# A change to a kernel

A Trainium2 kernel in raw Bass. Each change is traced through the code before it is run; then its result is given, and at the end why.

## The inputs

The reference program's inputs, by name, type and shape:

~~~text
x: float32 [2, 512, 1024]
ctx_4096: float32 [2, 1024, 1024]
L0_xattn_x1_scale: float32 [1]
L0_xattn_x1_zp: float32 [1]
L0_xattn_x2_scale: float32 [1]
L0_xattn_x2_zp: float32 [1]
L0_ffn_gate_w: float32 [1025, 3]
L0_ffn_gate_b: float32 [3]
L0_ffn_w1: float32 [3, 1024, 1024]
L0_ffn_b1: float32 [3, 1024]
L0_ffn_w2: float32 [3, 1024, 1024]
L0_ffn_b2: float32 [3, 1024]
~~~

## The kernel

This version passes the check below. Parts that the changes do not touch are left out, as marked.

~~~python
from contextlib import ExitStack
import concourse.bass as bass
from concourse import mybir
B, S, D = 2, 512, 1024
KC = 1024
P = 128
NE = 3
TOP_K = 2
VISION = int(S * 0.3)
LN_EPS = 1e-5
QC = 128.0
TT = S // P
KT = D // P
H = D // 2
PAIRS = B * TOP_K
UNITS = 4
CH = 4
RAW = 8
CTXN = B * KT
ALU = mybir.AluOpType
ACT = mybir.ActivationFunctionType
AX = mybir.AxisListType
F32 = mybir.dt.float32
F32R = mybir.dt.float32r
BF16 = mybir.dt.bfloat16
U8 = mybir.dt.uint8
I32 = mybir.dt.int32
EXPERT_ACT = [ACT.Tanh, ACT.Gelu, ACT.Silu]
def build(nc, x, ctx_in, s1, z1, s2, z2, gate_w, gate_b, w1, b1, w2, b2, out):
    x_v = x.rearrange("b (t p) d -> (b t) p d", p=P)
    out_v = out.rearrange("b (t p) d -> (b t) p d", p=P)
    ctx_v = ctx_in.rearrange("b (k p) n -> (b k) p n", p=P)
    w1_v = w1.rearrange("e (k p) n -> p (e k) n", p=P)
    w2_v = w2.rearrange("e (k p) n -> p (e k) n", p=P)
    b1_v = b1.rearrange("e (f p) -> (e f) p", p=P)
    with ExitStack() as st:
        at = [(nc.sbuf_base + 63) // 64 * 64]
        def sb(name, shape, dt, offset=None):
            size = {F32: 4, F32R: 4, I32: 4, BF16: 2, U8: 1}[dt]
            for n in shape[1:]:
                size *= n
            here = at[0] if offset is None else offset
            if offset is None:
                at[0] += (size + 31) // 32 * 32
            return nc.alloc_sbuf_tensor_at(name, shape, dt, offset=here)
        def sem(name):
            return st.enter_context(nc.semaphore(name))
# ... lines 48 to 54 left out
        xres = sb("xres", [P, B * TT, D], F32)
# ... lines 56 to 60 left out
        hbuf = sb("hbuf", [P, 2, D], F32)
# ... lines 62 to 66 left out
        q1T = []
# ... lines 68 to 70 left out
        q1u = sb("q1u", [P, 2, D], U8, o); o += 2 * D
        ctxu = sb("ctxu", [P, 2, D], U8, o); o += 2 * D
        ybuf = sb("ybuf", [P, 2, D], F32, o); o += 2 * D * 4
        ident = sb("ident", [P, P], F32)
# ... lines 75 to 78 left out
        gw = sb("gw", [P, KT, 4], F32)
        gw_hi = sb("gw_hi", [P, KT, 4], F32R)
        gw_lo = sb("gw_lo", [P, KT, 4], F32R)
        gw_last = sb("gw_last", [P, NE], F32)
        gb = sb("gb", [P, NE], F32)
        b1n = sb("b1n", [NE * KT, P], F32)
        b1T = sb("b1T", [P, NE * KT], F32)
        qp = sb("qp", [P, 4], F32)
        qc = sb("qc", [P, 8], F32)
        inv1, inv2, s12, d1, d2, c1, cd, kd = (qc[:, i:i + 1] for i in range(8))
# ... lines 89 to 107 left out
        ps = st.enter_context(nc.psum_tensor("ps", [P, 8, 512], F32))
        x_in = [sem(f"x_in{i}") for i in range(B * TT)]
        raw_in = [sem(f"raw_in{i}") for i in range(RAW)]
        small_in = sem("small_in")
        b2_in = sem("b2_in")
        raw_done = sem("raw_done")
        const_ready = sem("const_ready")
        qc_ready = sem("qc_ready")
        gw_ready = sem("gw_ready")
# ... lines 117 to 119 left out
        scales_in = sem("scales_in")
# ... lines 121 to 123 left out
        norm1_done = sem("norm1_done")
        q1u_ready = sem("q1u_ready")
        q1_ready = sem("q1_ready")
        q1T_ps = sem("q1T_ps")
        q1T_ready = sem("q1T_ready")
        ctxq_ready = sem("ctxq_ready")
        attn_done = sem("attn_done")
        rterm_ready = sem("rterm_ready")
        col_ready = sem("col_ready")
        xcol_ready = sem("xcol_ready")
        y_ready = sem("y_ready")
# ... lines 135 to 145 left out
        sel_ready = sem("sel_ready")
        b1T_ps = sem("b1T_ps")
        b1T_ready = sem("b1T_ready")
        w_hi_ready = sem("w_hi_ready")
        g1_done = sem("g1_done")
        act_ready = sem("act_ready")
        act_lo_ready = sem("act_lo_ready")
        g2_done = sem("g2_done")
        y2_done = sem("y2_done")
        b2_used = sem("b2_used")
        out_done = sem("out_done")
        SMALL = 4
        def raw_chunk(n):
            return raw[:, n, :].rearrange("p (k n) -> p k n", k=2)
        block = st.enter_context(nc.Block())
        @block.sync
        def _(sp):
            with nc.allow_non_contiguous_dma(reason="scales, on every partition"):
                for i, a in enumerate((s1, z1, s2, z2)):
                    sp.dma_start(qp[:, i:i + 1], a.to_broadcast([P, 1])).then_inc(scales_in, 16)
            for b in range(B):
                for t in range(TT):
                    sp.dma_start(xres[:, b * TT + t, :], x_v[b * TT + t]).then_inc(x_in[b * TT + t], 16)
            for c in range(CTXN):
                if c >= RAW:
                    sp.wait_ge(raw_done, c - RAW + 1)
                sp.dma_start(raw[:, c % RAW, :], ctx_v[c]).then_inc(raw_in[c % RAW], 16)
            with sp.Fori(0, PAIRS) as p:
                sp.wait_ge(sel_ready, p + 1)
                e = sp.value_load(expert[0:1, bass.ds(p, 1)], min_val=0, max_val=NE - 1)
                for j in range(UNITS):
                    w_v = w1_v if j < 2 else w2_v
                    for g in range(CH):
                        n = CH * j + g
                        sp.wait_ge(raw_done, p * (UNITS * CH) + (CTXN + n - RAW + 1))
                        sp.dma_start(raw_chunk(n % RAW),
                                     w_v[:, bass.ds(e * KT + 2 * g, 2), (j % 2) * H:(j % 2 + 1) * H],
                                     ).then_inc(raw_in[n % RAW], 16)
                        if n == RAW:
                          sp.dma_start(b2row, b2[bass.ds(e, 1), :].to_broadcast([P, D])).then_inc(b2_in, 16)
        @block.gpsimd
        def _(pool):
            nc.gpsimd.memset(ones[:], 1.0).then_inc(const_ready, 1)
            nc.gpsimd.memset(ones_b[:], 1.0).then_inc(const_ready, 1)
            nc.gpsimd.memset(gw[:], 0.0).then_inc(const_ready, 1)
            pool.wait_ge(const_ready, 3)
            nc.gpsimd.affine_select(out=ident[:], in_=ones[:], compare_op=ALU.is_equal, fill=0.0, base=0,
                                    pattern=[[-1, P]], channel_multiplier=1).then_inc(const_ready, 1)
            nc.gpsimd.affine_select(out=ident_b[:], in_=ones_b[:], compare_op=ALU.is_equal, fill=0.0, base=0,
                                    pattern=[[-1, P]], channel_multiplier=1).then_inc(const_ready, 1)
            nc.gpsimd.affine_select(out=vis_text[:, 0, :], in_=ones[:, 0:TT], compare_op=ALU.is_ge, fill=0.0,
                                    base=VISION - 1, pattern=[[-P, TT]], channel_multiplier=-1
                                    ).then_inc(const_ready, 1)
            nc.gpsimd.affine_select(out=vis_text[:, 1, :], in_=ones[:, 0:TT], compare_op=ALU.is_ge, fill=0.0,
                                    base=-VISION, pattern=[[P, TT]], channel_multiplier=1
                                    ).then_inc(const_ready, 1)
            def centre_ctx(c):
                pool.wait_ge(raw_done, c + 1)
                nc.gpsimd.tensor_scalar(ctxq[c // KT][:, c % KT, :], ctxu[:, c % 2, :], -QC, 1.0,
                                        ALU.add, ALU.mult).then_inc(ctxq_ready, 1)
            def centre_q1(i):
                pool.wait_ge(q1u_ready, i + 1)
                if i >= 2:
                    pool.wait_ge(q1T_ps, i - 1)
                nc.gpsimd.tensor_scalar(q1[:, i % 2, :], q1u[:, i % 2, :], -QC, 1.0,
                                        ALU.add, ALU.mult).then_inc(q1_ready, 1)
            def add_column_term(b, t):
                if t == 0:
                    pool.wait_ge(col_ready, 2 * b + 2)
                pool.wait_ge(norm1_done, b * TT + t + 1)
                xt = xres[:, b * TT + t, :]
                nc.gpsimd.tensor_tensor(xt, xt, scratch[:].rearrange("p a n -> p (a n)"), ALU.add
                                        ).then_inc(xcol_ready, 1)
            for t in range(TT):
                centre_q1(t)
            for k in range(TT):
                centre_ctx(k)
            for t in range(TT):
                centre_q1(TT + t)
                centre_ctx(TT + t)
            add_column_term(0, 0)
            add_column_term(0, 1)
            centre_ctx(KT)
            add_column_term(0, 2)
            centre_ctx(KT + 1)
            add_column_term(0, 3)
            for k in range(2, KT):
                centre_ctx(KT + k)
            for t in range(TT):
                add_column_term(1, t)
            for b in range(B):
                for m in range(2 * TT):
                    pool.wait_ge(y2_done, (TOP_K * b + TOP_K - 1) * 2 * TT + m + 1)
                    t, c = b * TT + m % TT, (m // TT) * H
                    pool.dma_start(out_v[t, :, c:c + H], xres[:, t, c:c + H]).then_inc(out_done, 16)
            pool.wait_ge(out_done, 16 * B * 2 * TT)
        @block.scalar
        def _(act):
            with nc.allow_non_contiguous_dma(reason="small operands"):
                act.wait_ge(const_ready, 3)
                act.dma_start(gw[:, :, 0:NE], gate_w[0:D, :].rearrange("(k p) e -> p k e", p=P)
                              ).then_inc(small_in, 16)
                act.dma_start(gw_last[:], gate_w[D:D + 1, :].to_broadcast([P, NE])).then_inc(small_in, 16)
                act.dma_start(gb[:], gate_b.rearrange("(a e) -> a e", a=1).to_broadcast([P, NE])
                              ).then_inc(small_in, 16)
                act.dma_start(b1n[:], b1_v).then_inc(small_in, 16)
            def sqrt_var(i):
                act.wait_ge(var_ready, i)
                nc.scalar.activation(std[:], var[:], ACT.Sqrt).then_inc(std_ready, 1)
            def quant_ctx(c):
                act.wait_ge(raw_in[c % RAW], 16 * (c // RAW + 1))
                if c >= 2:
                    act.wait_ge(ctxq_ready, c - 1)
                nc.scalar.activation(ctxu[:, c % 2, :], raw[:, c % RAW, :], ACT.Identity,
                                     bias=qp[:, 3:4], scale=inv2).then_inc(raw_done, 1)
            def quant_q1(i):
                act.wait_ge(norm1_done, i + 1)
                if i >= 2:
                    act.wait_ge(q1_ready, i - 1)
                nc.scalar.activation(q1u[:, i % 2, :], hbuf[:, i % 2, :], ACT.Identity,
                                     bias=qp[:, 1:2], scale=inv1).then_inc(q1u_ready, 1)
            def col_term(b):
                act.wait_ge(attn_done, 5 * b + 3)
                if b:
                    act.wait_ge(xcol_ready, b * TT)
                    act.wait_ge(abs_ready, b * TT)
                for c in range(2):
                    nc.scalar.activation(scratch[:, c, :], ps[:, 4 + c, :], ACT.Copy, scale=c1
                                         ).then_inc(col_ready, 1)
            def attn_out(b, t):
                if t == 0:
                    act.wait_ge(rterm_ready, b + 1)
                act.wait_ge(attn_done, 5 * b + (t + 1 if t < 2 else t + 2))
                i = b * TT + t
                if i >= 2:
                    act.wait_ge(x1_ready, i - 1)
                for c in range(2):
                    nc.scalar.activation(ybuf[:, t % 2, c * H:(c + 1) * H], ps[:, 2 * (t % 2) + c, :],
                                         ACT.Identity, bias=rterm[:, i:i + 1], scale=s12).then_inc(y_ready, 1)
            def split_h(b, t):
                i = b * TT + t
                act.wait_ge(h_ready, i + 1)
                if i:
                    act.wait_ge(abs_ready, i)
                nc.scalar.activation(scratch[:].rearrange("p a n -> p (a n)"), hbuf[:, t % 2, :], ACT.Abs,
                                     accum_out=absum[:, i:i + 1]).then_inc(abs_ready, 1)
                act.wait_ge(hT_ps, i + 1)
                for c in range(2):
                    nc.scalar.activation(hT_hi[:, 4 * c:4 * c + 4, t * P:(t + 1) * P],
                                         ps[:, 4 + 2 * (t % 2) + c, :].rearrange("p (k s) -> p k s", k=4),
                                         ACT.Copy).then_inc(hT_hi_ready, 1)
            def gate_logits(b):
                act.wait_ge(logitT_ps, b + 1)
                nc.scalar.activation(lgT, ps[0:4, 0, :], ACT.Copy).then_inc(logitT_ready, 1)
            def gate_exp(b):
                act.wait_ge(exp_in, b + 1)
                nc.scalar.activation(ex[:], lg[:], ACT.Exp).then_inc(exp_ready, 1)
            nc.scalar.preload_act_table(ACT.Sqrt)
            act.wait_ge(qc_ready, 1)
            sqrt_var(1)
            for t in range(TT):
                quant_q1(t)
            for k in range(TT):
                if k == 2:
                    sqrt_var(2)
                quant_ctx(k)
            for t in range(TT):
                quant_q1(TT + t)
                quant_ctx(TT + t)
            col_term(0)
            for t in range(TT):
                attn_out(0, t)
                quant_ctx(KT + t)
            for k in range(TT, KT):
                quant_ctx(KT + k)
            sqrt_var(3)
            for t in range(TT):
                split_h(0, t)
            gate_logits(0)
            gate_exp(0)
            def w_hi_chunk(n_of_p, p, n):
                u, g = n // CH, n % CH
                act.wait_ge(raw_in[n % RAW], p * (16 * UNITS * CH // RAW) + 16 * (CTXN // RAW + n // RAW + 1))
                if g == 0 and n_of_p is not None:
                    act.wait_ge(*n_of_p)
                nc.scalar.activation(w_hi[u % 2][:, 2 * g:2 * g + 2, :], raw_chunk(n % RAW), ACT.Copy
                                     ).then_inc(w_hi_ready, 1)
            for g in range(CH):
                w_hi_chunk(None, 0, g)
            col_term(1)
            for t in range(TT):
# ... lines 337 to 371 left out
        def _(dve):
            steps = [0]
            def then(ins):
                steps[0] += 1
                ins.then_inc(dve_step, 1)
                dve.wait_ge(dve_step, steps[0])
            V = nc.vector
            def tile_stats(b, t, src):
                for c in range(2):
                    last = V.bn_stats(bn[:, t, c, :], src[:, c * H:(c + 1) * H])
                then(last)
                then(V.bn_aggr(mv[:, t, :], bn[:, t].rearrange("p a s -> p (a s)")))
            def var_out():
                V.tensor_scalar(var[:], mv[:, :, 1], LN_EPS, None, ALU.add).then_inc(var_ready, 1)
            def rsqrt(i):
                dve.wait_ge(std_ready, i)
                then(V.reciprocal(rt[:, 0, :], std[:]))
                then(V.tensor_tensor(rt[:, 1, :], rt[:, 0, :], var[:], ALU.mult))
                then(V.tensor_tensor(rt[:, 2, :], rt[:, 1, :], rt[:, 0, :], ALU.mult))
                then(V.tensor_scalar(rt[:, 1, :], rt[:, 2, :], -0.5, 1.5, ALU.mult, ALU.add))
                then(V.tensor_tensor(rstd[:], rt[:, 1, :], rt[:, 0, :], ALU.mult))
            def norm(b, t, src):
                return V.tensor_scalar(hbuf[:, t % 2, :], src, mv[:, t, 0:1], rstd[:, t:t + 1],
                                       ALU.subtract, ALU.mult)
            def x_stats(b, t):
                dve.wait_ge(x_in[b * TT + t], 16)
                tile_stats(b, t, xres[:, b * TT + t, :])
            def norm_x(i):
                if i >= 2:
                    dve.wait_ge(q1u_ready, i - 1)
                norm(i // TT, i % TT, xres[:, i, :]).then_inc(norm1_done, 1)
            def load_q1T(i):
                b, t = i // TT, i % TT
                dve.wait_ge(q1T_ps, i + 1)
                V.tensor_copy(q1T[b][:, :, t * P:(t + 1) * P],
                              ps[:, 6, :].bitcast(BF16).rearrange("p (k s) -> p k s", k=KT)
                              ).then_inc(q1T_ready, 1)
            def row_term(b):
                a = b * TT
                dve.wait_ge(rowsum_ps, b + 1)
                then(V.tensor_scalar(rterm[:, a:a + TT], ps[:, 7, a:a + TT], d2, cd, ALU.mult, ALU.add))
                V.tensor_scalar(rterm[:, a:a + TT], rterm[:, a:a + TT], s12, None, ALU.mult
                                ).then_inc(rterm_ready, 1)
            def attn_add(b, t):
                i = b * TT + t
                dve.wait_ge(y_ready, 2 * i + 2)
                dve.wait_ge(xcol_ready, i + 1)
                V.tensor_tensor(xres[:, i, :], ybuf[:, t % 2, :], xres[:, i, :], ALU.add).then_inc(x1_ready, 1)
                dve.wait_ge(x1_ready, i + 1)
                tile_stats(b, t, xres[:, i, :])
            def h_tile(b, t):
                i = b * TT + t
                if t >= 2:
                    dve.wait_ge(hT_ps, i - 1)
                    dve.wait_ge(abs_ready, i - 1)
                norm(b, t, xres[:, i, :]).then_inc(h_ready, 1)
            def h_lo(b, t):
                i = b * TT + t
                for c in range(2):
                    dve.wait_ge(hT_hi_ready, 2 * i + c + 1)
                    V.tensor_tensor(hT_lo[:, 4 * c:4 * c + 4, t * P:(t + 1) * P],
                                    ps[:, 4 + 2 * (t % 2) + c, :].rearrange("p (k s) -> p k s", k=4),
                                    hT_hi[:, 4 * c:4 * c + 4, t * P:(t + 1) * P].bitcast(F32),
                                    ALU.subtract).then_inc(hT_lo_ready, 1)
            def choose(b):
                dve.wait_ge(abs_ready, (b + 1) * TT)
                ab = absum[:, b * TT:(b + 1) * TT]
                V.tensor_tensor(vt[:, 0, :], vis_text[:, 0, :], ab, ALU.mult).then_inc(vt_ready, 1)
                V.tensor_tensor(vt[:, 1, :], vis_text[:, 1, :], ab, ALU.mult).then_inc(vt_ready, 1)
                dve.wait_ge(ratio_ps, b + 1)
                then(V.tensor_reduce(vts[:], ps[:, 1, 0:2 * TT].rearrange("p (a t) -> p a t", a=2), AX.X, ALU.add))
                then(V.tensor_scalar(ratio[:, 0:1], vts[:, 0:1], 1.0 / (VISION * D), 1e-8, ALU.mult, ALU.add))
                then(V.reciprocal(ratio[:, 1:2], ratio[:, 0:1]))
                then(V.tensor_scalar(ratio[:, 2:3], vts[:, 1:2], 1.0 / ((S - VISION) * D), ratio[:, 1:2],
                                     ALU.mult, ALU.mult))
                then(V.scalar_tensor_tensor(out=gbias[:], in0=gw_last[:], scalar=ratio[:, 2:3], in1=gb[:],
                                            op0=ALU.mult, op1=ALU.add))
                dve.wait_ge(logit_ps, b + 1)
                lps = ps[:, 4, 0:4 * TT].rearrange("p (t e) -> p e t", e=4)
                for e in range(NE):
                    last = V.tensor_scalar(sc[:, e, :], lps[:, e, :], gbias[:, e:e + 1], None, ALU.add)
                then(last)
                top, low, mid, a, c = (sel[:, i, :] for i in range(5))
                then(V.tensor_tensor(a, sc[:, 0, :], sc[:, 1, :], ALU.max))
                then(V.tensor_tensor(top, a, sc[:, 2, :], ALU.max))
                for e in range(NE):
                    last = V.tensor_tensor(lg[:, e, :], sc[:, e, :], top, ALU.subtract)
                last.then_inc(exp_in, 1)
                dve.wait_ge(exp_ready, b + 1)
                then(V.tensor_tensor(a, ex[:, 0, :], ex[:, 1, :], ALU.add))
                then(V.tensor_tensor(c, a, ex[:, 2, :], ALU.add))
                then(V.reciprocal(a, c))
                for e in range(NE):
                    last = V.tensor_tensor(sc[:, e, :], ex[:, e, :], a, ALU.mult)
                then(last)
                V.tensor_tensor(a, sc[:, 0, :], sc[:, 1, :], ALU.max)
                then(V.tensor_tensor(c, sc[:, 0, :], sc[:, 1, :], ALU.min))
                V.tensor_tensor(top, a, sc[:, 2, :], ALU.max)
                V.tensor_tensor(low, c, sc[:, 2, :], ALU.min)
                then(V.tensor_tensor(a, a, sc[:, 2, :], ALU.min))
                then(V.tensor_tensor(mid, a, c, ALU.max))
                one = lambda i: pick[0:1, i:i + 1]
                s0 = lambda e: sc[0:1, e, 0:1]
                V.tensor_tensor(one(0), s0(0), top[0:1, 0:1], ALU.is_ge)
                V.tensor_tensor(one(1), s0(1), top[0:1, 0:1], ALU.is_ge)
                V.tensor_tensor(one(2), s0(1), low[0:1, 0:1], ALU.is_le)
                then(V.tensor_tensor(one(3), s0(2), low[0:1, 0:1], ALU.is_le))
                V.tensor_scalar(one(0), one(0), -1.0, 1.0, ALU.mult, ALU.add)
                V.tensor_scalar(one(1), one(1), -1.0, 2.0, ALU.mult, ALU.add)
                then(V.tensor_scalar(one(4), one(2), -1.0, 2.0, ALU.mult, ALU.add))
                then(V.tensor_tensor(one(5), one(0), one(1), ALU.mult))
                then(V.scalar_tensor_tensor(out=one(6), in0=one(4), scalar=one(3), in1=one(2),
                                            op0=ALU.mult, op1=ALU.add))
                then(V.tensor_tensor(one(7), one(5), one(6), ALU.add))
                V.tensor_copy(expert[0:1, 2 * b:2 * b + 1], one(5)).then_inc(sel_ready, 1)
                V.tensor_scalar(expert[0:1, 2 * b + 1:2 * b + 2], one(7), -1.0, 3.0, ALU.mult, ALU.add
                                ).then_inc(sel_ready, 1)
                then(V.tensor_tensor(a, top, mid, ALU.add))
                then(V.tensor_scalar(c, a, 1e-8, None, ALU.add))
                then(V.reciprocal(a, c))
                V.tensor_tensor(gate[:, 8 * b:8 * b + 4], top, a, ALU.mult)
                then(V.tensor_tensor(gate[:, 8 * b + 4:8 * b + 8], mid, a, ALU.mult))
            def w_lo_chunk(p, n):
                u, g = n // CH, n % CH
                dve.wait_ge(w_hi_ready, p * (UNITS * CH) + n + 1)
                V.tensor_tensor(w_lo[u % 2][:, 2 * g:2 * g + 2, :], raw_chunk(n % RAW),
                                w_hi[u % 2][:, 2 * g:2 * g + 2, :].bitcast(F32), ALU.subtract
                                ).then_inc(raw_done, 1)
            dve.wait_ge(scales_in, 16 * 4)
            V.reciprocal(inv1, qp[:, 0:1])
            V.reciprocal(inv2, qp[:, 2:3])
            V.tensor_tensor(s12, qp[:, 0:1], qp[:, 2:3], ALU.mult)
            V.tensor_scalar(d1, qp[:, 1:2], -1.0, QC, ALU.mult, ALU.add)
            then(V.tensor_scalar(d2, qp[:, 3:4], -1.0, QC, ALU.mult, ALU.add))
            V.tensor_tensor(c1, s12, d1, ALU.mult)
            then(V.tensor_scalar(kd, d1, float(KC), None, ALU.mult))
            V.tensor_tensor(cd, kd, d2, ALU.mult).then_inc(qc_ready, 1)
            for t in range(TT):
                x_stats(0, t)
            var_out()
            rsqrt(1)
            norm_x(0)
            norm_x(1)
            dve.wait_ge(b1T_ps, 1)
            V.tensor_copy(b1T[:], ps[:, 0, 0:NE * KT]).then_inc(b1T_ready, 1)
            dve.wait_ge(small_in, 16 * SMALL)
            then(V.tensor_copy(gw_hi[:], gw[:]))
            V.tensor_tensor(gw_lo[:], gw[:], gw_hi[:].bitcast(F32), ALU.subtract).then_inc(gw_ready, 1)
            norm_x(2)
            norm_x(3)
            load_q1T(0)
            x_stats(1, 0)
            load_q1T(1)
            x_stats(1, 1)
            load_q1T(2)
            x_stats(1, 2)
            load_q1T(3)
            x_stats(1, 3)
            var_out()
            rsqrt(2)
            norm_x(4)
            norm_x(5)
            row_term(0)
            norm_x(6)
            load_q1T(4)
            norm_x(7)
            load_q1T(5)
            load_q1T(6)
            load_q1T(7)
            for t in range(TT):
                attn_add(0, t)
            var_out()
            rsqrt(3)
            row_term(1)
            h_tile(0, 0)
            for t in range(TT):
                if t + 1 < TT:
                    h_tile(0, t + 1)
                h_lo(0, t)
            choose(0)
            for g in range(CH):
                w_lo_chunk(0, g)
            for t in range(TT):
                attn_add(1, t)
            var_out()
            rsqrt(4)
            with dve.Fori(0, B) as b:
                for s in range(TOP_K):
                    p = b * TOP_K + s
                    for f in range(KT):
                        dve.wait_ge(act_ready, p * KT + f + 1)
                        V.tensor_tensor(act_lo[:, f, :], scratch[:, f % 2, :], act_hi[:, f, :].bitcast(F32),
                                        ALU.subtract).then_inc(act_lo_ready, 1)
                        w_lo_chunk(p, CH * (f // TT + 1) + f % TT)
                        if f >= TT:
                            t = f - TT
                            if t == 0:
                                dve.wait_ge(b2_in, p * 16 + 16)
                                dve.wait_ge(act_lo_ready, p * KT + f)
                            xt = xres[:, bass.ds(b * TT + t, 1), :].rearrange("p a n -> p (a n)")
                            V.scalar_tensor_tensor(out=xt, in0=b2row, scalar=gate[:, bass.ds(p * TT + t, 1)],
                                                   in1=xt, op0=ALU.mult, op1=ALU.add).then_inc(b2_used, 1)
                    dve.wait_ge(b2_used, p * TT + TT)
                    def result(m):
                        dve.wait_ge(g2_done, p * KT + m + 1)
                        c = (m // TT) * H
                        xt = xres[:, bass.ds(b * TT + m % TT, 1), c:c + H].rearrange("p a n -> p (a n)")
                        V.scalar_tensor_tensor(out=xt, in0=ps[:, 2 + m % 2, :],
                                               scalar=gate[:, bass.ds(p * TT + m % TT, 1)],
                                               in1=xt, op0=ALU.mult, op1=ALU.add).then_inc(y2_done, 1)
                    for g in range(CH):
                        w_lo_chunk(p, CH * 3 + g)
                    if s == 0:
                        for m in range(TT):
                            result(m)
                        for g in range(CH):
                            w_lo_chunk(p, CH * 4 + g)
                            result(TT + g)
                    else:
                        with dve.If(b == 0):
                            h_tile(1, 0)
                            h_tile(1, 1)
                        result(0)
                        with dve.If(b == 0):
                            h_tile(1, 2)
                            h_lo(1, 0)
                            h_tile(1, 3)
                            h_lo(1, 1)
                        result(1)
                        with dve.If(b == 0):
                            h_lo(1, 2)
                            h_lo(1, 3)
                        result(2)
                        with dve.If(b == 0):
                            choose(1)
                        result(3)
                        for g in range(CH):
                            with dve.If(b == 0):
                                w_lo_chunk(1, CH * 4 + g)
                            result(TT + g)
        @block.tensor
        def _(pe):
            T = nc.tensor
            def transpose_q1(i):
                pe.wait_ge(q1_ready, i + 1)
                if i:
                    pe.wait_ge(q1T_ready, i)
                bank = ps[:, 6, :].bitcast(BF16)
                for k in range(KT):
                    last = T.transpose(bank[:, k * P:(k + 1) * P], q1[:, i % 2, k * P:(k + 1) * P], ident_b[:])
                last.then_inc(q1T_ps, 1)
            def row_sums(b):
                pe.wait_ge(q1T_ready, b * TT + TT)
                for t in range(TT):
                    for k in range(KT):
                        last = T.matmul(ps[:, 7, b * TT + t:b * TT + t + 1], q1T[b][:, k, t * P:(t + 1) * P],
                                        ones_b[:, 0:1], start=k == 0, stop=k == KT - 1)
                last.then_inc(rowsum_ps, 1)
            def attention(b):
                for k in range(KT):
                    pe.wait_ge(ctxq_ready, b * KT + k + 1)
                    for t in range(2):
                        for c in range(2):
                            last = T.matmul(ps[:, 2 * t + c, :], q1T[b][:, k, t * P:(t + 1) * P],
                                            ctxq[b][:, k, c * H:(c + 1) * H], start=k == 0, stop=k == KT - 1)
                        if k == KT - 1:
                            last.then_inc(attn_done, 1)
                    for c in range(2):
                        last = T.matmul(ps[:, 4 + c, :], ones_b[:], ctxq[b][:, k, c * H:(c + 1) * H],
                                        start=k == 0, stop=k == KT - 1)
                    if k == KT - 1:
                        last.then_inc(attn_done, 1)
                    if b == 0 and k >= TT:
                        transpose_q1(k)
                for t in range(2, TT):
                    pe.wait_ge(y_ready, 2 * (b * TT + t - 1))
                    for k in range(KT):
                        for c in range(2):
                            last = T.matmul(ps[:, 2 * (t % 2) + c, :], q1T[b][:, k, t * P:(t + 1) * P],
                                            ctxq[b][:, k, c * H:(c + 1) * H], start=k == 0, stop=k == KT - 1)
                    last.then_inc(attn_done, 1)
            def transpose_h(b, t):
                i = b * TT + t
                pe.wait_ge(h_ready, i + 1)
                if t >= 2:
                    pe.wait_ge(hT_lo_ready, 2 * (i - 1))
                for k in range(KT):
                    last = T.transpose(ps[:, 4 + 2 * (t % 2) + k // 4, (k % 4) * P:(k % 4 + 1) * P],
                                       hbuf[:, t % 2, k * P:(k + 1) * P], ident[:])
                last.then_inc(hT_ps, 1)
            def gate_product(b, t):
                pe.wait_ge(hT_lo_ready, 2 * (b * TT + t) + 2)
                tok = slice(t * P, (t + 1) * P)
                n = 0
                for k in range(KT):
                    for g, h in ((gw_hi, hT_hi), (gw_lo, hT_hi), (gw_hi, hT_lo)):
                        last = T.matmul(ps[0:4, 0, tok], g[:, k, :], h[:, k, tok],
                                        start=n == 0, stop=n == 3 * KT - 1)
                        n += 1
                if t == TT - 1:
                    last.then_inc(logitT_ps, 1)
            def gate_turn(b):
                pe.wait_ge(vt_ready, 2 * b + 2)
                T.matmul(ps[:, 1, 0:2 * TT], ones[:], vt[:].rearrange("p a t -> p (a t)"), start=True, stop=True
                         ).then_inc(ratio_ps, 1)
                pe.wait_ge(logitT_ready, b + 1)
                for t in range(TT):
                    last = T.transpose(ps[:, 4, 4 * t:4 * t + 4], lgT[:, t * P:(t + 1) * P], ident[0:4, 0:4])
                last.then_inc(logit_ps, 1)
            pe.wait_ge(const_ready, 7)
            pe.wait_ge(small_in, 16 * SMALL)
            T.transpose(ps[:, 0, 0:NE * KT], b1n[:], ident[0:NE * KT, 0:NE * KT]).then_inc(b1T_ps, 1)
            for t in range(TT):
                transpose_q1(t)
            row_sums(0)
            pe.wait_ge(b1T_ready, 1)
            attention(0)
            row_sums(1)
            pe.wait_ge(col_ready, 2)
            for t in range(TT):
                if t == 1:
                    pe.wait_ge(rterm_ready, 2)
                transpose_h(0, t)
                if t:
                    if t == 1:
                        pe.wait_ge(y_ready, 2 * TT)
                        pe.wait_ge(gw_ready, 1)
                    gate_product(0, t - 1)
            gate_product(0, TT - 1)
            gate_turn(0)
            pe.wait_ge(exp_in, 1)
            attention(1)
            pe.wait_ge(y_ready, 4 * TT)
            with pe.Fori(0, B) as b:
                for s in range(TOP_K):
                    p = b * TOP_K + s
                    for f in range(KT):
                        j, g = f // TT, f % TT
                        if f >= 2:
                            pe.wait_ge(act_ready, p * KT + f - 1)
                        n = 0
                        fs = slice(g * P, (g + 1) * P)
                        for k in range(KT):
                            if g == 0 and k % 2 == 0:
                                pe.wait_ge(raw_done, p * (UNITS * CH) + (CTXN + CH * j + k // 2 + 1))
                            for w, h in ((w_hi, hT_hi), (w_hi, hT_lo), (w_lo, hT_hi)):
                                last = T.matmul(ps[:, f % 2, :], w[j][:, k, fs], h[:, k, :],
                                                start=n == 0, stop=n == 3 * KT - 1)
                                n += 1
                        last.then_inc(g1_done, 1)
                    for m in range(2 * TT):
                        j, t = m // TT, m % TT
                        if m >= 2:
                            pe.wait_ge(y2_done, p * KT + m - 1)
                        n = 0
                        tok = slice(t * P, (t + 1) * P)
                        for k in range(KT):
                            if t == 0 and k % 2 == 0:
                                pe.wait_ge(raw_done, p * (UNITS * CH) + (CTXN + CH * (2 + j) + k // 2 + 1))
                            if m == 0:
                                pe.wait_ge(act_lo_ready, p * KT + k + 1)
                            for a, w in ((act_hi, w_hi), (act_hi, w_lo), (act_lo, w_hi)):
                                last = T.matmul(ps[:, 2 + m % 2, :], a[:, k, tok], w[j][:, k, :],
                                                start=n == 0, stop=n == 3 * KT - 1)
                                n += 1
                        last.then_inc(g2_done, 1)
                        if s == 1 and m < 3:
                            with pe.If(b == 0):
# ... lines 740 to 747 left out
_INS = ["x", "ctx_4096", "L0_xattn_x1_scale", "L0_xattn_x1_zp", "L0_xattn_x2_scale", "L0_xattn_x2_zp",
        "L0_ffn_gate_w", "L0_ffn_gate_b", "L0_ffn_w1", "L0_ffn_b1", "L0_ffn_w2", "L0_ffn_b2"]
def kernel(**inputs):
# ... lines 751 to 755 left out
    for name in _INS:
        a = np.ascontiguousarray(inputs[name])
        arrays[f"in_{name}_dram"] = a
        args.append(nc.dram_tensor(f"in_{name}_dram", a.shape, mybir.dt.from_np(a.dtype), kind="ExternalInput").ap())
    out = nc.dram_tensor("out_0_dram", (B, S, D), F32, kind="ExternalOutput").ap()
# ... lines 761 to 764 left out
~~~

## The check

Each version is built for the chip and then run in the instruction-level simulator with its race detector on. The run must end, and the outputs must be finite and agree with the reference within bounds. A version can fail by a data race, a semaphore race, a deadlock, NaN or inf, wrong values, a read of memory that it has not written, or a refusal by the build. The simulator fills memory that was never written with NaN and refuses most reads of bytes that still belong to an earlier tile.

## Change 1, to the kernel above

~~~diff
--- before.py
+++ after.py
@@ -25,6 +25,7 @@
 BF16 = mybir.dt.bfloat16
 U8 = mybir.dt.uint8
 I32 = mybir.dt.int32
+ATT_BANK = [0, 2, 6, 0]
 EXPERT_ACT = [ACT.Tanh, ACT.Gelu, ACT.Silu]
 def build(nc, x, ctx_in, s1, z1, s2, z2, gate_w, gate_b, w1, b1, w2, b2, out):
     x_v = x.rearrange("b (t p) d -> (b t) p d", p=P)
@@ -153,23 +154,42 @@
         g2_done = sem("g2_done")
         y2_done = sem("y2_done")
         b2_used = sem("b2_used")
-        out_done = sem("out_done")
+        out_done = [sem(f"out_done{b}") for b in range(B)]
         SMALL = 4
         def raw_chunk(n):
             return raw[:, n, :].rearrange("p (k n) -> p k n", k=2)
         block = st.enter_context(nc.Block())
+        def store_results(eng, b):
+            for m in range(2 * TT):
+                eng.wait_ge(y2_done, (TOP_K * b + TOP_K - 1) * 2 * TT + m + 1)
+                t, c = b * TT + m % TT, (m // TT) * H
+                eng.dma_start(out_v[t, :, c:c + H], xres[:, t, c:c + H]).then_inc(out_done[b], 16)
+            eng.wait_ge(out_done[b], 16 * 2 * TT)
         @block.sync
         def _(sp):
-            with nc.allow_non_contiguous_dma(reason="scales, on every partition"):
-                for i, a in enumerate((s1, z1, s2, z2)):
-                    sp.dma_start(qp[:, i:i + 1], a.to_broadcast([P, 1])).then_inc(scales_in, 16)
-            for b in range(B):
-                for t in range(TT):
-                    sp.dma_start(xres[:, b * TT + t, :], x_v[b * TT + t]).then_inc(x_in[b * TT + t], 16)
-            for c in range(CTXN):
+            def load_x(b):
+                for i in range(b * TT, (b + 1) * TT):
+                    sp.dma_start(xres[:, i, :], x_v[i]).then_inc(x_in[i], 16)
+            def load_ctx(c):
                 if c >= RAW:
                     sp.wait_ge(raw_done, c - RAW + 1)
                 sp.dma_start(raw[:, c % RAW, :], ctx_v[c]).then_inc(raw_in[c % RAW], 16)
+            load_x(0)
+            with nc.allow_non_contiguous_dma(reason="small operands"):
+                for i, a in enumerate((s1, z1, s2, z2)):
+                    sp.dma_start(qp[:, i:i + 1], a.to_broadcast([P, 1])).then_inc(scales_in, 16)
+                load_x(1)
+                for c in range(KT):
+                    load_ctx(c)
+                sp.wait_ge(const_ready, 3)
+                sp.dma_start(gw[:, :, 0:NE], gate_w[0:D, :].rearrange("(k p) e -> p k e", p=P)
+                             ).then_inc(small_in, 16)
+                sp.dma_start(gw_last[:], gate_w[D:D + 1, :].to_broadcast([P, NE])).then_inc(small_in, 16)
+                sp.dma_start(gb[:], gate_b.rearrange("(a e) -> a e", a=1).to_broadcast([P, NE])
+                             ).then_inc(small_in, 16)
+                sp.dma_start(b1n[:], b1_v).then_inc(small_in, 16)
+            for c in range(KT, CTXN):
+                load_ctx(c)
             with sp.Fori(0, PAIRS) as p:
                 sp.wait_ge(sel_ready, p + 1)
                 e = sp.value_load(expert[0:1, bass.ds(p, 1)], min_val=0, max_val=NE - 1)
@@ -183,6 +203,7 @@
                                      ).then_inc(raw_in[n % RAW], 16)
                         if n == RAW:
                           sp.dma_start(b2row, b2[bass.ds(e, 1), :].to_broadcast([P, D])).then_inc(b2_in, 16)
+            store_results(sp, 1)
         @block.gpsimd
         def _(pool):
             nc.gpsimd.memset(ones[:], 1.0).then_inc(const_ready, 1)
@@ -233,22 +254,9 @@
                 centre_ctx(KT + k)
             for t in range(TT):
                 add_column_term(1, t)
-            for b in range(B):
-                for m in range(2 * TT):
-                    pool.wait_ge(y2_done, (TOP_K * b + TOP_K - 1) * 2 * TT + m + 1)
-                    t, c = b * TT + m % TT, (m // TT) * H
-                    pool.dma_start(out_v[t, :, c:c + H], xres[:, t, c:c + H]).then_inc(out_done, 16)
-            pool.wait_ge(out_done, 16 * B * 2 * TT)
+            store_results(pool, 0)
         @block.scalar
         def _(act):
-            with nc.allow_non_contiguous_dma(reason="small operands"):
-                act.wait_ge(const_ready, 3)
-                act.dma_start(gw[:, :, 0:NE], gate_w[0:D, :].rearrange("(k p) e -> p k e", p=P)
-                              ).then_inc(small_in, 16)
-                act.dma_start(gw_last[:], gate_w[D:D + 1, :].to_broadcast([P, NE])).then_inc(small_in, 16)
-                act.dma_start(gb[:], gate_b.rearrange("(a e) -> a e", a=1).to_broadcast([P, NE])
-                              ).then_inc(small_in, 16)
-                act.dma_start(b1n[:], b1_v).then_inc(small_in, 16)
             def sqrt_var(i):
                 act.wait_ge(var_ready, i)
                 nc.scalar.activation(std[:], var[:], ACT.Sqrt).then_inc(std_ready, 1)
@@ -258,7 +266,7 @@
                     act.wait_ge(ctxq_ready, c - 1)
                 nc.scalar.activation(ctxu[:, c % 2, :], raw[:, c % RAW, :], ACT.Identity,
                                      bias=qp[:, 3:4], scale=inv2).then_inc(raw_done, 1)
-            def quant_q1(i):
+            def quant_x(i):
                 act.wait_ge(norm1_done, i + 1)
                 if i >= 2:
                     act.wait_ge(q1_ready, i - 1)
@@ -280,7 +288,7 @@
                 if i >= 2:
                     act.wait_ge(x1_ready, i - 1)
                 for c in range(2):
-                    nc.scalar.activation(ybuf[:, t % 2, c * H:(c + 1) * H], ps[:, 2 * (t % 2) + c, :],
+                    nc.scalar.activation(ybuf[:, t % 2, c * H:(c + 1) * H], ps[:, ATT_BANK[t] + c, :],
                                          ACT.Identity, bias=rterm[:, i:i + 1], scale=s12).then_inc(y_ready, 1)
             def split_h(b, t):
                 i = b * TT + t
@@ -304,25 +312,24 @@
             act.wait_ge(qc_ready, 1)
             sqrt_var(1)
             for t in range(TT):
-                quant_q1(t)
+                quant_x(t)
             for k in range(TT):
-                if k == 2:
-                    sqrt_var(2)
                 quant_ctx(k)
-            for t in range(TT):
-                quant_q1(TT + t)
-                quant_ctx(TT + t)
+            sqrt_var(2)
+            for k in range(TT, KT):
+                quant_ctx(k)
             col_term(0)
             for t in range(TT):
                 attn_out(0, t)
                 quant_ctx(KT + t)
+            sqrt_var(3)
+            for t in range(TT):
+                split_h(0, t)
+            nc.scalar.preload_act_table(ACT.Exp)
+            gate_logits(0)
+            gate_exp(0)
             for k in range(TT, KT):
                 quant_ctx(KT + k)
-            sqrt_var(3)
-            for t in range(TT):
-                split_h(0, t)
-            gate_logits(0)
-            gate_exp(0)
             def w_hi_chunk(n_of_p, p, n):
                 u, g = n // CH, n % CH
                 act.wait_ge(raw_in[n % RAW], p * (16 * UNITS * CH // RAW) + 16 * (CTXN // RAW + n // RAW + 1))
@@ -400,6 +407,11 @@
                 if i >= 2:
                     dve.wait_ge(q1u_ready, i - 1)
                 norm(i // TT, i % TT, xres[:, i, :]).then_inc(norm1_done, 1)
+            def quant_x(i):
+                dve.wait_ge(norm1_done, i + 1)
+                dve.wait_ge(q1_ready, i - 1)
+                V.tensor_scalar(q1u[:, i % 2, :], hbuf[:, i % 2, :], inv1, qp[:, 1:2], ALU.mult, ALU.add
+                                ).then_inc(q1u_ready, 1)
             def load_q1T(i):
                 b, t = i // TT, i % TT
                 dve.wait_ge(q1T_ps, i + 1)
@@ -421,6 +433,8 @@
                 tile_stats(b, t, xres[:, i, :])
             def h_tile(b, t):
                 i = b * TT + t
+                if b and t == 0:
+                    dve.wait_ge(b2_used, TOP_K * TT)
                 if t >= 2:
                     dve.wait_ge(hT_ps, i - 1)
                     dve.wait_ge(abs_ready, i - 1)
@@ -497,52 +511,58 @@
                 V.tensor_tensor(w_lo[u % 2][:, 2 * g:2 * g + 2, :], raw_chunk(n % RAW),
                                 w_hi[u % 2][:, 2 * g:2 * g + 2, :].bitcast(F32), ALU.subtract
                                 ).then_inc(raw_done, 1)
-            dve.wait_ge(scales_in, 16 * 4)
-            V.reciprocal(inv1, qp[:, 0:1])
-            V.reciprocal(inv2, qp[:, 2:3])
-            V.tensor_tensor(s12, qp[:, 0:1], qp[:, 2:3], ALU.mult)
-            V.tensor_scalar(d1, qp[:, 1:2], -1.0, QC, ALU.mult, ALU.add)
-            then(V.tensor_scalar(d2, qp[:, 3:4], -1.0, QC, ALU.mult, ALU.add))
-            V.tensor_tensor(c1, s12, d1, ALU.mult)
-            then(V.tensor_scalar(kd, d1, float(KC), None, ALU.mult))
-            V.tensor_tensor(cd, kd, d2, ALU.mult).then_inc(qc_ready, 1)
+            def dve_constants():
+                dve.wait_ge(scales_in, 16 * 4)
+                V.reciprocal(inv1, qp[:, 0:1])
+                V.reciprocal(inv2, qp[:, 2:3])
+                V.tensor_tensor(s12, qp[:, 0:1], qp[:, 2:3], ALU.mult)
+                V.tensor_scalar(d1, qp[:, 1:2], -1.0, QC, ALU.mult, ALU.add)
+                then(V.tensor_scalar(d2, qp[:, 3:4], -1.0, QC, ALU.mult, ALU.add))
+                V.tensor_tensor(c1, s12, d1, ALU.mult)
+                then(V.tensor_scalar(kd, d1, float(KC), None, ALU.mult))
+                V.tensor_tensor(cd, kd, d2, ALU.mult).then_inc(qc_ready, 1)
             for t in range(TT):
                 x_stats(0, t)
             var_out()
+            dve_constants()
             rsqrt(1)
             norm_x(0)
             norm_x(1)
-            dve.wait_ge(b1T_ps, 1)
-            V.tensor_copy(b1T[:], ps[:, 0, 0:NE * KT]).then_inc(b1T_ready, 1)
-            dve.wait_ge(small_in, 16 * SMALL)
-            then(V.tensor_copy(gw_hi[:], gw[:]))
-            V.tensor_tensor(gw_lo[:], gw[:], gw_hi[:].bitcast(F32), ALU.subtract).then_inc(gw_ready, 1)
             norm_x(2)
             norm_x(3)
+            x_stats(1, 0)
             load_q1T(0)
-            x_stats(1, 0)
+            x_stats(1, 1)
             load_q1T(1)
-            x_stats(1, 1)
+            x_stats(1, 2)
             load_q1T(2)
-            x_stats(1, 2)
+            x_stats(1, 3)
             load_q1T(3)
-            x_stats(1, 3)
             var_out()
             rsqrt(2)
             norm_x(4)
             norm_x(5)
+            quant_x(4)
+            quant_x(5)
+            norm_x(6)
+            norm_x(7)
+            quant_x(6)
             row_term(0)
-            norm_x(6)
             load_q1T(4)
-            norm_x(7)
+            quant_x(7)
             load_q1T(5)
             load_q1T(6)
             load_q1T(7)
             for t in range(TT):
                 attn_add(0, t)
             var_out()
+            dve.wait_ge(small_in, 16 * SMALL)
+            then(V.tensor_copy(gw_hi[:], gw[:]))
+            V.tensor_tensor(gw_lo[:], gw[:], gw_hi[:].bitcast(F32), ALU.subtract).then_inc(gw_ready, 1)
+            dve.wait_ge(b1T_ps, 1)
+            V.tensor_copy(b1T[:], ps[:, 7, 64:64 + NE * KT]).then_inc(b1T_ready, 1)
+            row_term(1)
             rsqrt(3)
-            row_term(1)
             h_tile(0, 0)
             for t in range(TT):
                 if t + 1 < TT:
@@ -571,18 +591,18 @@
                             xt = xres[:, bass.ds(b * TT + t, 1), :].rearrange("p a n -> p (a n)")
                             V.scalar_tensor_tensor(out=xt, in0=b2row, scalar=gate[:, bass.ds(p * TT + t, 1)],
                                                    in1=xt, op0=ALU.mult, op1=ALU.add).then_inc(b2_used, 1)
-                    dve.wait_ge(b2_used, p * TT + TT)
                     def result(m):
+                        if m == 0:
+                            dve.wait_ge(b2_used, p * TT + TT)
                         dve.wait_ge(g2_done, p * KT + m + 1)
                         c = (m // TT) * H
                         xt = xres[:, bass.ds(b * TT + m % TT, 1), c:c + H].rearrange("p a n -> p (a n)")
                         V.scalar_tensor_tensor(out=xt, in0=ps[:, 2 + m % 2, :],
                                                scalar=gate[:, bass.ds(p * TT + m % TT, 1)],
                                                in1=xt, op0=ALU.mult, op1=ALU.add).then_inc(y2_done, 1)
-                    for g in range(CH):
-                        w_lo_chunk(p, CH * 3 + g)
                     if s == 0:
                         for m in range(TT):
+                            w_lo_chunk(p, CH * 3 + m)
                             result(m)
                         for g in range(CH):
                             w_lo_chunk(p, CH * 4 + g)
@@ -591,16 +611,20 @@
                         with dve.If(b == 0):
                             h_tile(1, 0)
                             h_tile(1, 1)
+                        w_lo_chunk(p, CH * 3)
                         result(0)
                         with dve.If(b == 0):
                             h_tile(1, 2)
                             h_lo(1, 0)
                             h_tile(1, 3)
                             h_lo(1, 1)
+                        w_lo_chunk(p, CH * 3 + 1)
                         result(1)
                         with dve.If(b == 0):
                             h_lo(1, 2)
                             h_lo(1, 3)
+                        w_lo_chunk(p, CH * 3 + 2)
+                        w_lo_chunk(p, CH * 3 + 3)
                         result(2)
                         with dve.If(b == 0):
                             choose(1)
@@ -632,7 +656,7 @@
                     pe.wait_ge(ctxq_ready, b * KT + k + 1)
                     for t in range(2):
                         for c in range(2):
-                            last = T.matmul(ps[:, 2 * t + c, :], q1T[b][:, k, t * P:(t + 1) * P],
+                            last = T.matmul(ps[:, ATT_BANK[t] + c, :], q1T[b][:, k, t * P:(t + 1) * P],
                                             ctxq[b][:, k, c * H:(c + 1) * H], start=k == 0, stop=k == KT - 1)
                         if k == KT - 1:
                             last.then_inc(attn_done, 1)
@@ -644,10 +668,14 @@
                     if b == 0 and k >= TT:
                         transpose_q1(k)
                 for t in range(2, TT):
-                    pe.wait_ge(y_ready, 2 * (b * TT + t - 1))
+                    if t == 2:
+                        pe.wait_ge(rterm_ready, b + 1)
+                        pe.wait_ge(q1T_ready, B * TT)
+                    else:
+                        pe.wait_ge(y_ready, 2 * b * TT + 2)
                     for k in range(KT):
                         for c in range(2):
-                            last = T.matmul(ps[:, 2 * (t % 2) + c, :], q1T[b][:, k, t * P:(t + 1) * P],
+                            last = T.matmul(ps[:, ATT_BANK[t] + c, :], q1T[b][:, k, t * P:(t + 1) * P],
                                             ctxq[b][:, k, c * H:(c + 1) * H], start=k == 0, stop=k == KT - 1)
                     last.then_inc(attn_done, 1)
             def transpose_h(b, t):
@@ -679,18 +707,19 @@
                     last = T.transpose(ps[:, 4, 4 * t:4 * t + 4], lgT[:, t * P:(t + 1) * P], ident[0:4, 0:4])
                 last.then_inc(logit_ps, 1)
             pe.wait_ge(const_ready, 7)
-            pe.wait_ge(small_in, 16 * SMALL)
-            T.transpose(ps[:, 0, 0:NE * KT], b1n[:], ident[0:NE * KT, 0:NE * KT]).then_inc(b1T_ps, 1)
             for t in range(TT):
                 transpose_q1(t)
             row_sums(0)
-            pe.wait_ge(b1T_ready, 1)
             attention(0)
+            pe.wait_ge(y_ready, 2 * TT - 2)
             row_sums(1)
+            pe.wait_ge(small_in, 16 * SMALL)
+            T.transpose(ps[:, 7, 64:64 + NE * KT], b1n[:], ident[0:NE * KT, 0:NE * KT]).then_inc(b1T_ps, 1)
             pe.wait_ge(col_ready, 2)
             for t in range(TT):
                 if t == 1:
                     pe.wait_ge(rterm_ready, 2)
+                    pe.wait_ge(b1T_ready, 1)
                 transpose_h(0, t)
                 if t:
                     if t == 1:
~~~

### Trace

**Step 1. Hunks.**
- `ATT_BANK = [0, 2, 6, 0]`: attention tile t uses banks 0/1, 2/3, 6/7, 0/1.
- `out_done` becomes one semaphore per batch; `store_results` is shared.
- SP: loads reordered; the small DMAs move from ACT to SP behind `const_ready >= 3`; SP stores batch 1.
- Pool stores batch 0 only.
- ACT: `quant_q1` renamed `quant_x`, now tiles 0..3 only; `sqrt_var(2)` and `quant_ctx(12..15)` moved; Exp preload.
- DVE: new `quant_x(4..7)` writing `q1u`; new `b2_used` wait in `h_tile(1,0)`; constants, `gw_hi/lo` and the `b1T` copy moved; `b1T` source is now bank 7, columns 64..88.
- DVE loop: `b2_used` wait moves into `result(0)`; `w_lo_chunk(p, 12..15)` interleaved with results.
- PE: banks from `ATT_BANK`; new waits for t = 2, 3; b1 transpose moved after `row_sums(1)`.

**Step 2. `q1u_ready` with two producers.** ACT gives counts 1..4, DVE gives 5..8. `norm_x(5)` waits `q1u_ready >= 4` before `quant_x(4)` issues, so ACT's four come first. `norm_x(6)` waits for 5 and `norm_x(7)` for 6, both from earlier DVE instructions. `quant_x(i)` waits `q1_ready >= i - 1`, so Pool has read that `q1u` slot. `inv1` was followed by a `then` wait in `dve_constants`. All operands are SBUF, which VectorE reads and writes. The counts are unambiguous.

**Step 3. Early phase, can it lock?** ACT: `qc_ready`, `sqrt_var(1)`, `quant_x(0..3)`, `quant_ctx(0..3)`, `sqrt_var(2)`, `quant_ctx(4..7)`. Pool: `centre_q1(0..3)`, `centre_ctx(0..3)`, then `centre_q1(4+t)`, `centre_ctx(4+t)`. PE `transpose_q1(4)` follows k = 4. DVE `quant_x(6)` needs `q1_ready >= 5`, from `centre_q1(4)`, needing only `quant_x(4)`. `load_q1T(4)` needs `centre_ctx(4)`, reachable. `centre_q1(6)` needs `q1T_ps >= 5` and `q1u_ready >= 7`, met. `quant_x(7)` needs `centre_q1(5)`, met. `transpose_q1(7)` follows k = 7. No cycle. The small DMAs on SP precede `load_ctx(8)` and need only Pool's memsets.

**Step 4. Banks 6/7, batch 0.** Tile 2 waits `rterm_ready >= 1` (bank 7 read by `row_term(0)`) and `q1T_ready >= 8` (bank 6 read by `load_q1T(7)`). Tile 3 waits `y_ready >= 2`, freeing banks 0/1. `row_sums(1)` waits `y_ready >= 6`, tile 2 evacuated. The transpose into bank 7 follows; DVE waits `b1T_ps >= 1` before both the copy and `row_term(1)`, so its bank-7 reads follow both PE writes. `transpose_h(0,1)` waits `rterm_ready >= 2` and `b1T_ready`. The transpose's first-matmul flag clears bits only, so the row sums in columns 4..8 remain readable. Closed by those waits.

**Step 5. Middle phase, can it lock?** `attn_out(0,2)` waits `x1_ready >= 1`: `attn_add(0,0)` needs `y_ready >= 2` and `add_column_term(0,0)`. `quant_ctx(10)` needs `centre_ctx(8)`, after column terms 0 and 1; `quant_ctx(11)` needs `centre_ctx(9)`. These are met before `sqrt_var(3)`. `quant_ctx(12..15)` now follow `gate_exp(0)`; PE `attention(1)` needs them only after `exp_in >= 1`, and `exp_in` does not depend on them. No cycle.

**Step 6. `raw_done` order.** ACT gives counts 1..16 through `quant_ctx`, DVE gives 17 onward through `w_lo_chunk`. `w_lo_chunk(0,0)` waits `w_hi_ready >= 1`, issued by ACT after `quant_ctx(15)`, and ScalarE's queue is strict FIFO; the chunk DMA into slot g also waits `raw_done >= 9 + g`. The 16 ACT increments precede DVE's first. `ctxu` slot reuse keeps `ctxq_ready >= c - 1`.

**Step 7. Banks 6/7, batch 1.** Tile 2 of `attention(1)` writes banks 6/7. Last readers were `split_h(0,3)` on ACT and `h_lo(0,3)` on DVE; PE waited `hT_lo_ready >= 8` in `gate_product(0,3)`, and `h_lo` waited `hT_hi_ready`. Tile 3 waits `y_ready >= 10`, i.e. `attn_out(1,0)`. `attn_out(1,t)` reading `ATT_BANK` is inside the function changed. The later `transpose_h(1,·)` follows `pe.wait_ge(y_ready, 4 * TT)`. Ordered.

**Step 8. Results against the last weight unit.** PE at m = 4 waits, for k = 0, 2, 4, 6, `raw_done >= 16p + 16 + 12 + k//2 + 1`, i.e. `w_lo_chunk(p,12..15)`, and `y2_done >= 8p + 3`. For s = 0 DVE runs chunk 12, result 0, ..., chunk 15, result 3; result 3 needs `g2_done` of m = 3, which needs `y2_done >= 8p + 2`. Met. Chunk 12 writes `w_lo[1]`, last read by PE at f = 4..7. It waits `w_hi_ready`, and DVE already waited `act_ready` for f = 7 in the f loop. Moving it later cannot remove that. For s = 1, b = 0: `h_tile(1,2)` needs `hT_ps >= 5` from PE lines after m = 0, and `h_lo(1,0)` needs ACT's `split_h(1,0)`. Chunks 13..15 now come after those on DVE. Could ACT's `w_hi` chunks wait behind them? `w_hi_chunk` waits `raw_in`, and chunk n's DMA waits for `raw_done` of chunk n − 8; chunks 12..15 need chunks 4..7, long done. Next-pair chunks 0..3 need chunks 8..11 plus `sel_ready`. Next-pair chunk 4 needs chunk 12. None needs 13..15 before `split_h`, as far as printed. The ACT loop (lines 337 to 371) and PE lines 740 to 747 are left out.

**Step 9. The removed `b2_used` wait.** Before, `dve.wait_ge(b2_used, p*TT+TT)` preceded everything after the f loop. `result(0)` keeps it before touching `xres`. `h_tile(1,0)` waits `b2_used >= 8`, which for p = 1 equals the old value. Only `w_lo_chunk(p,12)` loses it, and it touches `raw`, `w_hi`, `w_lo`, none of them `xres`, `b2row` or `gate`. The next `b2row` DMA at n = 8 of pair p+1 waits `raw_done >= 16(p+1) + 17`, i.e. `w_lo_chunk(p,16)`, issued after `result(0)` waited `b2_used`. For p = 1 that chunk sits after `result(0)` too. Closed by that wait.

**Step 10. Moved constants and stores.** `gw` memset precedes the SP DMA via `const_ready >= 3`; at that point the three memsets give 1..3 and the selects follow `pool.wait_ge(const_ready, 3)`. `gw_last` and `gb` are read in `choose`, after the `small_in` wait. ACT reads of `b1T` are in omitted lines; they follow PE work behind `b1T_ready`. SP stores batch 1 after `y2_done >= 24 + m + 1` and waits 128 on its own semaphore; Pool uses thresholds 9..16. The stores cover disjoint `out_v` tiles. ACT's `var` and `std` reuse: `var_out` 3 follows `rsqrt(2)`; `sqrt_var(3)` follows `var_ready >= 3`. `quant_x(6)`, `quant_x(7)` read `hbuf` before `h_tile(0,·)` overwrites it; Pool's `centre_q1(7)` waited `q1u_ready >= 8`, and `load_q1T(7)` follows it.

**Step 11. Weighing.** No printed access lacks an ordering wait and no wait cycle appears. The riskiest new access is attention tile 2 writing banks 6/7, closed by `pe.wait_ge(rterm_ready, b + 1)` and `pe.wait_ge(q1T_ready, B * TT)`, with `y_ready >= 2*TT - 2` guarding the later reuse. Residual risk lies in the omitted ACT loop, aliased buffers, and rounding of the uint8 conversion on VectorE, which the Trainium skill does not say. The forecast is a pass.

Verdict before the run: it passes the check (chance of passing: 66 in 100).

### Result

The version passed the check.

## Why change 1 passed

A near version failed with a data race:

~~~text
RaceCondition: Single-core race (core 0)
WRITE(hbuf_59) without proper synchronization with prior op READ(hbuf_59) which is DVE instruction #55, but this WRITE is only synchronized with DVE instructions through #54.
Prior Instruction I-1226 : DVE TensorScalarPtr wait:S[q1_ready]>=3 out=[dt.uint8@q1u_66_set:[[2048, 128], [1, 1024]]] in=[dt.float32@hbuf_59_set:[[2048, 128], [1, 1024]], dt.float32@qc_82_set:[[8, 128], [1, 1]], dt.float32@qp_81_set+1:[[4, 128], [1, 1]]] op0=AluOpType.mult reverse0=False op1=AluOpType.add reverse1=False apply_transpose=False is_tensor_scalar_addr=False is_scalar_tensor_tensor=False is_tensor_tensor_scan=False negate_second_output=False  update:S[q1u_ready]++1
[cut]
~~~

From that version to this one:

~~~diff
--- before.py
+++ after.py
@@ -405,5 +405,5 @@
                 tile_stats(b, t, xres[:, b * TT + t, :])
             def norm_x(i):
-                if 2 <= i < TT:
+                if i >= 2:
                     dve.wait_ge(q1u_ready, i - 1)
                 norm(i // TT, i % TT, xres[:, i, :]).then_inc(norm1_done, 1)
@@ -434,4 +434,6 @@
             def h_tile(b, t):
                 i = b * TT + t
+                if b and t == 0:
+                    dve.wait_ge(b2_used, TOP_K * TT)
                 if t >= 2:
                     dve.wait_ge(hT_ps, i - 1)
@@ -590,6 +592,7 @@
                             V.scalar_tensor_tensor(out=xt, in0=b2row, scalar=gate[:, bass.ds(p * TT + t, 1)],
                                                    in1=xt, op0=ALU.mult, op1=ALU.add).then_inc(b2_used, 1)
-                    dve.wait_ge(b2_used, p * TT + TT)
                     def result(m):
+                        if m == 0:
+                            dve.wait_ge(b2_used, p * TT + TT)
                         dve.wait_ge(g2_done, p * KT + m + 1)
                         c = (m // TT) * H
~~~

Moving `quant_x(4..7)` to DVE puts the reader and the next writer of each `hbuf` slot on one engine. `quant_x(4)` reads slot 0 and `norm_x(6)` overwrites it. The line that orders them is unchanged from the original kernel: `if i >= 2: dve.wait_ge(q1u_ready, i - 1)`. There it waited for ACT's read. Now `norm_x(6)` waits for 5 and `norm_x(7)` for 6, the counts raised by DVE's `quant_x(4)` and `quant_x(5)`.

The near version had `if 2 <= i < TT`, so tiles 4 to 7 did not wait. The two `b2_used` hunks of the diff act later, in the expert loop, and do not order this pair. The prior read I-1226 waits `q1_ready>=3` and updates `q1u_ready`, so it is `quant_x(4)`. The writer is cut from the message; the next write of slot 0 in the code is `norm_x(6)`. Counting the printed DVE instructions gives #54 for `norm_x(5)` and #55 for `quant_x(4)`. The write was synchronized only through #54, by the wait `norm1_done >= 6` in `quant_x(5)`.

The deciding rule comes from the message: a DVE write into an `hbuf` slot needs a wait or an explicit drain after DVE's own earlier read of the same bytes. The Trainium skill, "VectorE: DVE Perf Modes", measures stale data only for a same-engine read after a write. It does not cover a write after a read. The effect on a chip is not run, for either version.

The trace in hindsight. The forecast was right. Step 2 decided it by recording that `norm_x(6)` waits for 5 and `norm_x(7)` for 6, though it treated them as semaphore counts and did not name the `hbuf` overwrite. Step 11 ranked banks 6/7 as riskiest, while the near version broke on `hbuf`.

Step 3 is false in "needing only `quant_x(4)`". `centre_q1(4)` also waits `q1T_ps >= 3` and follows `centre_ctx(0..3)` on Pool. Both are reachable, so no cycle results.

Steps 7 (`transpose_h(1,·)`), 8 (ACT loop, `hT_ps >= 5`) and 10 (`b1T` reads) rested on left-out lines. The pass settles those, the aliased buffers and the uint8 conversion on VectorE, in the simulator only.

To carry over. When a reader of a two-slot buffer moves onto the engine that writes it, check that a wait or an explicit drain still orders the next write of each slot after the read. The race detector does not accept queue order on DVE for that pair.
